# A change to a kernel

A Trainium2 kernel in raw Bass. Each change is traced through the code before it is run; then its result is given, and at the end why.

## The inputs

From the reference program:

~~~python
kernel_name = 'mk_decoder_postln_d2_seqx_r8_df1e29'
~~~

The reference program's inputs, by name, type and shape:

~~~text
x: float32 [1, 1024, 128]
ctx_1024: float32 [1, 6404, 128]
mask_BxS2_ik0: int32 [1, 6404]
L0_attn_W_qkv: float32 [384, 128]
L0_attn_W_out: float32 [128, 128]
L0_xattn_Wq: float32 [128, 128]
L0_xattn_bq: float32 [128]
L0_xattn_Wk: float32 [128, 128]
L0_xattn_bk: float32 [128]
L0_xattn_Wv: float32 [128, 128]
L0_xattn_bv: float32 [128]
L0_xattn_Wo: float32 [128, 128]
L0_xattn_bo: float32 [128]
L0_ffn_Wqkv: float32 [6, 128, 3072]
L0_ffn_q_scale: float32 [6, 64]
L0_ffn_k_scale: float32 [6, 64]
L0_ffn_Wo: float32 [6, 1024, 128]
L0_ffn_ln_g: float32 [6, 128]
L0_ffn_ln_b: float32 [6, 128]
L0_ffn_W1: float32 [6, 128, 682]
L0_ffn_b1: float32 [6, 682]
L0_ffn_W2: float32 [6, 341, 128]
L0_ffn_b2: float32 [6, 128]
L1_attn_qkv_w: float32 [384, 128]
L1_attn_q_norm_w: float32 [8]
L1_attn_q_norm_b: float32 [8]
L1_attn_k_norm_w: float32 [8]
L1_attn_k_norm_b: float32 [8]
L1_attn_proj_w: float32 [128, 128]
L1_attn_proj_b: float32 [128]
L1_xattn_Wq: float32 [128, 1024]
L1_xattn_Wk: float32 [128, 1024]
L1_xattn_Wv: float32 [128, 1024]
L1_xattn_Wo: float32 [1024, 128]
L1_xattn_bo: float32 [128]
L1_ffn_w_gate: float32 [384, 128]
L1_ffn_w_up: float32 [384, 128]
L1_ffn_w_down: float32 [128, 384]
~~~

## The kernel

This version passes the check below. Parts that the changes do not touch are left out, as marked.

~~~python
from contextlib import ExitStack
import numpy as np
import concourse.bass as bass
from concourse import mybir
F32 = mybir.dt.float32
F32R = mybir.dt.float32r
BF16 = mybir.dt.bfloat16
ALU = mybir.AluOpType
ACT = mybir.ActivationFunctionType
AX = mybir.AxisListType
P = 128
T = 1024
D = 128
NTOK = T // P
BANK = 512
EPS = 1e-5
MASKED = -1e30
# ... lines 18 to 21 left out
WIN = 32
LDIM = 64
LHEADS = 16
LINNER = LHEADS * LDIM
LPAIRS = LHEADS // 2
SPAN = P + WIN
# ... lines 28 to 34 left out
class Scope:
    def __init__(self, nc, ctx, tag):
        self.nc, self.ctx, self.tag = nc, ctx, tag
        self.sems = []
        ctx.callback(self.clear_semaphores)
    def clear_semaphores(self):
        if self.sems:
            self.nc.clear_and_free_semaphores(self.sems)
            self.nc.all_engine_barrier()
    def sb(self, name, shape, dt=F32):
        return self.ctx.enter_context(self.nc.sbuf_tensor(f"{self.tag}_{name}", shape, dt))
    def ps(self, name, shape, dt=F32):
        return self.ctx.enter_context(self.nc.psum_tensor(f"{self.tag}_{name}", shape, dt))
    def sem(self, name):
        self.sems.append(self.nc.alloc_semaphore(f"{self.tag}_{name}"))
        return self.sems[-1]
class Norm:
    def __init__(self, s, name, z, out, g, psum, ready, ready_per, work=None):
        self.z, self.out, self.ones, self.eps, self.ident, self.psum = z, out, g.mean_mat, g.eps, g.ident, psum
        self.inv = s.sb(f"{name}_inv", [P, NTOK])
        self.ready, self.ready_per = ready, ready_per
        self.dev, self.sq = work or (s.sb(f"{name}_dev", [P, T]), s.sb(f"{name}_sq", [P, T]))
        self.mean_done = s.sem(f"{name}_mean_done")
        self.dev_done = s.sem(f"{name}_dev_done")
        self.sq_done = s.sem(f"{name}_sq_done")
        self.var_done = s.sem(f"{name}_var_done")
        self.std_done = s.sem(f"{name}_std_done")
        self.inv_done = s.sem(f"{name}_inv_done")
        self.spread_done = s.sem(f"{name}_spread_done")
        self.gain_done = s.sem(f"{name}_gain_done")
        self.done = s.sem(f"{name}_done")
# ... lines 66 to 81 left out
    def vector(self, dve, i=None, gain=None, shift=None):
# ... lines 83 to 87 left out
        if gain is None:
            dve.tensor_tensor(self.out[:], self.dev[:], self.psum[:], ALU.mult).then_inc(self.done, 1)
        else:
            dve.scalar_tensor_tensor(out=self.dev[:], in0=self.dev[:], scalar=gain, in1=self.psum[:],
                                     op0=ALU.mult, op1=ALU.mult).then_inc(self.gain_done, 1)
            dve.wait_ge(self.gain_done, at(i, 1, 1))
            dve.tensor_scalar(self.out[:], self.dev[:], shift, None, ALU.add).then_inc(self.done, 1)
    def scalar(self, act, i=None):
        act.wait_ge(self.dev_done, at(i, 1, 1))
        act.activation(self.sq[:], self.dev[:], ACT.Square).then_inc(self.sq_done, 1)
        act.wait_ge(self.var_done, at(i, 1, 1))
        act.activation(self.inv[:], self.psum[:, 0:NTOK], ACT.Sqrt, bias=self.eps[:, 0:1]).then_inc(self.std_done, 1)
def load_stage(nc, A, g):
    with ExitStack() as ctx:
        s = Scope(nc, ctx, "load")
        loaded = s.sem("loaded")
        block = ctx.enter_context(nc.Block())
        @block.sync
        def _(sp):
            sp.dma_start(g.xT[:], A["xT"]).then_inc(loaded, 16)
# ... lines 108 to 113 left out
def linear_attention_stage(nc, A, g):
    BUCKET = 64
    NB = T // BUCKET
    with ExitStack() as ctx:
# ... lines 118 to 137 left out
        loaded = s.sem("loaded")
# ... lines 139 to 221 left out
        def _(dve):
# ... lines 223 to 229 left out
            for t in range(NTOK):
                dve.wait_ge(kv_done, 2 * (t + 1))
                linked(dve.tensor_reduce(peak[:], heads(qkv_ps[:, t % 2, 0:D]), AX.X, ALU.max))
                dve.tensor_tensor(heads(q[:, t, :]), heads(qkv_ps[:, t % 2, 0:D]),
                                  peak[:].unsqueeze(2).to_broadcast([P, SMALL_HEADS, SMALL_DIM]),
                                  ALU.subtract).then_inc(q_shifted, 1)
# ... lines 236 to 238 left out
                dve.scalar_tensor_tensor(out=heads(q[:, t, :]), in0=heads(q[:, t, :]), scalar=SMALL_DIM ** -0.5,
                                         in1=total[:].unsqueeze(2).to_broadcast([P, SMALL_HEADS, SMALL_DIM]),
                                         op0=ALU.mult, op1=ALU.mult).then_inc(q_done, 1)
# ... lines 242 to 250 left out
            mask = same_head[:].unsqueeze(1).to_broadcast([P, NB, D])
            dve.tensor_tensor(mats[:, :, 0, :], sums[:, :, 0:D], mask, ALU.mult).then_inc(mats_done, 1)
            dve.tensor_tensor(mats[:, :, 1, :], sums[:, :, D:D + 1].to_broadcast([P, NB, D]), mask,
                              ALU.mult).then_inc(mats_done, 1)
            for t in range(NTOK):
# ... lines 256 to 259 left out
                linked(dve.reciprocal(den[:], den[:]))
                dve.tensor_tensor(att[:, t, :], small_ps[:, t % 2, 0:D], den[:], ALU.mult).then_inc(att_done, 1)
# ... lines 262 to 268 stand in the diff
        chunk_list = s.sb("chunk_list", [1, 16], mybir.dt.int32)
        n_active = s.sb("n_active", [1, 1], mybir.dt.int32)
        with ExitStack() as ctx:
            s = Scope(nc, ctx, "lst")
            mask = s.sb("mask", [NCH, BANK], mybir.dt.int32)
            maskf = s.sb("maskf", [NCH, BANK])
            consts = s.sb("consts", [NCH, 2 * NCH + 2])
# ... lines 276 to 280 left out
            loaded, link = s.sem("loaded"), s.sem("link")
            flag_done, place_ps, pick_done, list_ps = (
                s.sem(n) for n in ("flag_done", "place_ps", "pick_done", "list_ps"))
            block = ctx.enter_context(nc.Block())
            @block.sync
            def _(sp):
                sp.dma_start(mask[:], A["mask_rows"]).then_inc(loaded, 16)
                sp.dma_start(consts[:], A["chunk_consts"]).then_inc(loaded, 16)
            @block.tensor
            def _(pe):
                pe.wait_ge(flag_done, 1)
                pe.matmul(small[0:NCH, 0:1], consts[:, 0:NCH], flag[:], start=True, stop=True).then_inc(place_ps, 1)
# ... lines 293 to 297 left out
            def _(dve):
# ... lines 299 to 305 left out
                dve.tensor_scalar(pick[:], consts[:, NCH:2 * NCH], place[:, 0:1], flag[:, 0:1],
                                  ALU.is_equal, ALU.mult).then_inc(pick_done, 1)
# ... lines 308 to 311 left out
                dve.tensor_scalar(n_active[:], small2[0:1, NCH:NCH + 1], 1.0, None, ALU.max)
        count = lambda eng: eng.value_load(n_active[0:1, 0:1], min_val=1, max_val=NCH)
# ... lines 314 to 321 stand in the diff
    NS, NX = 16 * G, 8 * G
    RING = 3
    SCALE = SMALL_DIM ** -0.5
    TAIL = 4
    AHEAD = 11
    cols = lambda h: slice(h * BANK, (h + 1) * BANK)
    rows = lambda r: slice(r * W, (r + 1) * W)
    group = lambda m: (m // G, m % G)
    MAXIMA = [(t, 2 * (1 - pair) + m) for t in range(NTOK) for pair in range(2) for m in range(2)]
    def units_of(i):
        n, k = divmod(i, 16)
        later = (n + 1) if k < AHEAD else (n + 2)
        first = 2 * ((k - AHEAD) % 16)
        out = [("M", *group(later), t, r) for t, r in MAXIMA[first:first + 2]]
# ... lines 336 to 369 left out
    class Turn:
        def __init__(self, a, opening=False):
            self.a, self.opening = a, opening
# ... lines 373 to 388 left out
        def seen(self, u, before=0):
# ... lines 390 to 398 left out
    with ExitStack() as ctx:
# ... lines 400 to 403 left out
        w_o = s.sb("w_o", [P, D])
# ... lines 405 to 413 left out
        hi = s.sb("hi", [P, 2, BANK], F32R)
# ... lines 415 to 438 left out
        S = {n: s.sem(n) for n in names}
        flat = lambda b: sc[:, b:b + 2, :].rearrange("p a b -> p (a b)")
# ... lines 441 to 452 left out
        def source(src, at_, later):
# ... lines 454 to 457 left out
        def _(sp):
            for to, part in ((w_q, "wq"), (w_k, "wk"), (w_v, "wv"), (w_o, "wo"), (bias, "bias"), (bias_v, "bv"),
# ... lines 460 to 462 left out
            if count:
                sp.dma_start(mask_col[:], A["mask_col"]).then_inc(S["loaded"], 16)
                def fetch(n):
                    c, first = chunk(sp, n)
# ... lines 467 to 472 stand in the diff
        @block.tensor
        def _(pe):
            pe.wait_ge(S["loaded"], N_LOADED)
            pe.wait_ge(S["set_up"], 2)
            def body(at_, ahead, steps, units):
                def unit(u):
# ... lines 479 to 482 left out
                    if kind == "Q":
                        last = pe.matmul(to, w_q[:, n, :], q_src[:, cols(arg[0])], start=True, stop=True)
# ... lines 485 to 563 left out
        def _(act):
            act.wait_ge(S["loaded"], N_LOADED)
            act.sem_inc(S["acc_free"], 1)
# ... lines 567 to 614 left out
            act.activation(attT[:], flat(0), ACT.Copy).then_inc(S["attT_done"], 1)
            norm.scalar(act)
        @block.gpsimd
        def _(pool):
# ... lines 619 to 621 left out
                    pool.wait_ge(S["pool_set"], n)
                pool.memset(ap, value).then_inc(S["pool_set"], 1)
# ... lines 624 to 629 stand in the diff
                    mine = o[:, NT * h:NT * h + NT, R * n:R * n + R, :]
                    old = factor[:, n % 2, 0, NT * h:NT * h + NT, :].unsqueeze(3).to_broadcast([P, NT, R, E + 1])
                    pool.wait_ge(S["ring_free"], at_.seen(("O", later, n, h)))
                    pool.tensor_tensor(mine, mine, old, ALU.mult).then_inc(S["o_sum"], 1)
                    pool.wait_ge(S["o_sum"], at_.count(4 * G, 4 * G * later + 2 * k + 1 + O_BASE))
                    pool.tensor_tensor(mine, mine, o_new[:, h, :, :, :], ALU.add).then_inc(S["o_sum"], 1)
            run(pool, body)
        @block.vector
        def _(dve):
# ... lines 639 to 643 left out
            def masked(c):
                dve.wait_ge(S["chunk_in"], c)
                dve.tensor_scalar(extra[:], m_int[:], 0.0, MASKED, ALU.is_equal, ALU.mult).then_inc(S["extra_set"], 1)
            def body(at_, ahead, steps, units):
# ... lines 648 to 711 left out
                for (i, off), here in zip(steps, units):
# ... lines 713 to 716 left out
                    stages = [2 * (k - AHEAD), 2 * (k - AHEAD) + 1] if k in (AHEAD, AHEAD + 1) and at_.has(next_n[0]) else []
# ... lines 718 to 734 left out
def cross_attention_stage(nc, A, g):
# ... lines 736 to 738 left out
    NCH, NT, PER = len(chunks), len(tiles), BANK // P
# ... lines 740 to 748 left out
    NV, V_EARLY = len(groups), len(groups) - 3
    N_SUM = NT - 2
    RING = 9
    class Part:
        def __init__(self, sums, fills, ends, values):
# ... lines 754 to 801 left out
    first = Part(False, True, False, range(NV))
# ... lines 803 to 810 left out
    with ExitStack() as ctx:
# ... lines 812 to 815 left out
        w_o = s.sb("w_o", [P, 2, D])
# ... lines 817 to 838 left out
        S = {n: s.sem(n) for n in names}
# ... lines 840 to 843 left out
        class Where:
            def __init__(self, part, i, head, n, freed, copied):
                self.part, self.i, self.head, self.e = part, i, head, head % 2
                self.n0, self.freed0, self.copied0 = n, freed, copied
# ... lines 848 to 1032 left out
        def _(act):
            def body(at_):
                part, e = at_.part, at_.e
                nxt = 1 - e
                hi = 0
# ... lines 1038 to 1063 left out
                def buffer_free(t):
# ... lines 1065 to 1067 left out
                    elif part is not head_0:
                        held = NT - 1 - (NT - 1 - t) % RING
# ... lines 1070 to 1074 left out
                def weights(n):
# ... lines 1076 to 1082 left out
                for j, (pre, _, _) in enumerate(part.steps):
# ... lines 1084 to 1099 left out
                    for lo, width, n in copies:
                        act.wait_ge(S["hi_done"], at_.heads(NCH + 1, NCH + 1 + n))
                        act.activation(k_h1[0:GROUP, lo:lo + width], k_hl[0:GROUP, lo:lo + width], ACT.Copy)\
                           .then_inc(S["copy_done"], 1)
# ... lines 1104 to 1106 left out
        def _(pool):
# ... lines 1108 to 1113 left out
            pool.sem_inc(S["set_up"], 1)
            def body(at_):
# ... lines 1116 to 1118 left out
                for t in range(1, NT - 1):
# ... lines 1120 to 1123 left out
                    else:
                        pool.wait_ge(S["sum_done"], at_.heads(N_SUM, t - 1))
                        first_in = p_sum[:, e, :]
                    pool.tensor_tensor(p_sum[:, e, :], first_in, p_full[:, at_.buffer(t), :], ALU.add)\
                        .then_inc(S["sum_done"], 1)
                last = tiles[NT - 1][1]
                pool.wait_ge(S["exp_done"], at_.heads(2 * NT, 2 * NT))
                pool.wait_ge(S["sum_done"], at_.heads(N_SUM, N_SUM))
# ... lines 1132 to 1135 left out
        def _(dve):
            dve.memset(ones[:], 1.0).then_inc(S["set_up"], 1)
            dve.sem_inc(S["o_done"], 1)
            dve.wait_ge(S["consts"], 16)
            dve.tensor_scalar(y[:], g.xT[:], bias_o[:, 0:1], None, ALU.add).then_inc(S["y_sum"], 1)
            def body(at_):
                part_, e = at_.part, at_.e
                prev, nxt = 1 - e, 1 - e
                hi = 0
                for step in part_.steps:
                    for l, kind, c, t in [it for items in step for it in items]:
# ... lines 1147 to 1151 left out
                        elif kind == "K":
                            hi += 1
                            dve.wait_ge(S["up_done"], at_.heads(NCH, NCH + hi))
# ... lines 1155 to 1175 left out
                        elif kind == "Y":
# ... lines 1177 to 1181 left out
                            dve.sem_inc(S["ring_free"], 1)
                        if ins is not None:
                            ins.then_inc(S["ring_free"], 1)
                        if kind == "U":
                            dve.wait_ge(S["ring_free"], at_.free_through(l))
                            dve.wait_ge(S["acc_free"], at_.heads(1, 0))
                            dve.tensor_tensor(o[:], o_raw[:], inv[:], ALU.mult).then_inc(S["o_done"], 1)
# ... lines 1189 to 1193 left out
def small_heads_prologue(nc, A, g):
    HD = SMALL_HEADS * 2
    with ExitStack() as ctx:
# ... lines 1197 to 1207 left out
        loaded = s.sem("loaded")
# ... lines 1209 to 1211 left out
        sq_done = s.sem("sq_done")
# ... lines 1213 to 1237 left out
        def _(act):
            act.wait_ge(dev_done, 1)
            act.activation(sq[:], qk[:], ACT.Square).then_inc(sq_done, 1)
# ... lines 1241 to 1243 left out
        def _(dve):
# ... lines 1245 to 1252 left out
            linked(dve.tensor_scalar(mean[:], mean[:], 1.0 / SMALL_DIM, None, ALU.mult))
            dve.tensor_tensor(heads(qk[:]), src, spread(mean[:]), ALU.subtract).then_inc(dev_done, 1)
            dve.wait_ge(sq_done, 1)
# ... lines 1256 to 1258 left out
            linked(dve.tensor_tensor(heads(qk[:]), heads(qk[:]), spread(std[:]), ALU.mult))
            dve.wait_ge(loaded, 48)
            linked(dve.tensor_tensor(qk[:], qk[:], gain[:].unsqueeze(1).to_broadcast([P, NTOK, 2 * D]), ALU.mult))
            dve.tensor_tensor(qk[:], qk[:], shift[:].unsqueeze(1).to_broadcast([P, NTOK, 2 * D]), ALU.add)\
               .then_inc(normed, 1)
            dve.wait_ge(tr_done, 1)
            dve.tensor_copy(g.qnT[:], tr_ps[:, 0:T])
            dve.wait_ge(tr_done, 2)
# ... lines 1267 to 1292 stand in the diff
        sind = s.sb("sind", [P, 2, LINNER])
# ... lines 1294 to 1300 stand in the diff
        peak = s.sb("peak", [P, 4, 4])
        rsum = s.sb("rsum", [P, 4, 4])
# ... lines 1303 to 1305 left out
        att = s.sb("att", [P, LPAIRS, T])
        gate = probs[:].rearrange("p a b c -> p (a b c)")[:, 0:T]
        gate_2 = probs[:].rearrange("p a b c -> p (a b c)")[:, T:2 * T]
        xn_of = lambda h: weights_n[:, h, 0:BANK]
        pr = s.ps("pr", [P, 2 * BANK])
# ... lines 1311 to 1323 stand in the diff
        spare = weights_n[:].rearrange("p a b -> p (a b)")
        rstd = s.sb("rstd", [P, NTOK])
        norm2 = Norm(s, "ln2", gate, g.xT, g, pr, norm_in, 0, work=(spare[:, 0:T], spare[:, T:2 * T]))
        x_in = s.sb("x_in", [P, T])
        NP = LPAIRS
        PR = 4 * NTOK
        UN = NP // 2
        UNITS = UN * NTOK
        TR = 4 + 2 * UN
# ... lines 1333 to 1342 stand in the diff
        gates = (gate[:, half(0)], gate[:, half(1)], gate_2[:, half(0)])
        part_of = {"k": slice(LINNER, 2 * LINNER), "q": slice(0, LINNER), "v": slice(2 * LINNER, 3 * LINNER)}
# ... lines 1345 to 1362 stand in the diff
                                     (2, "w_split", at(i, 3, 5)), ("w_1", "h_ps", at(i, 2 * NH, 2 * NH)),
                                     ("w_2", "y2_ps", at(i, 2, 2)), ("vec", "xs_done", at(i, 2, 4))):
# ... lines 1365 to 1371 stand in the diff
        UNIT_STEPS = ("S", "W", "Tp", "Te", "exp", "Cp", "Ce", "att", "max", "shift", "total", "share", "weigh")
        pe_turns = {"k": -1.372, "q": -1.057, "v": -0.765, "x": -0.482, "Tk0": -0.458, "Tk1": -0.374, "Tq0":
# ... lines 1374 to 1404 left out
        copies = iter(("C" + kind[1:], n) for kind, n in tr_at)
        act_steps = [(x[0], *next(copies)) if x[1][0] == "C" else x for x in act_steps]
# ... lines 1407 to 1411 left out
        assert all(kind[0] != "C" and kind not in ("root", "exp") for kind, _ in act_early)
        assert pe_own.index(("x", NTOK - 1)) < pe_own.index(("Y", 0))
        assert ("k", 0, 1) not in pe_body or pe_body.index(("up", NH, 0)) < pe_body.index(("k", 0, 1))
        assert len(pr_at) == PR and len(tr_at) == TR * NTOK
        kind_at = lambda w, t: 2 * t + 1 - w
# ... lines 1417 to 1423 stand in the diff
                    pe.wait_ge(S["rot_done"], i * (2 * NTOK) + (kind_at(w, t) + 1))
                    if x >= 2:
# ... lines 1426 to 1431 left out
                def product(kind, t):
                    if kind in "qv":
                        n = i * (2 * NTOK) + (kind_at("vq".index(kind), t) + 1)
                        pe.wait_ge(S["sq_done"], n)
                        pe.wait_ge(S["copy_done"], n)
                        pe.wait_ge(S["cos_done"], n)
                    elif t:
                        pe.wait_ge(S["v_done"], i * (2 * NTOK) + 2 * t)
                    if t == 0:
                        pe.wait_ge(S["w_split"], i * 3 + ("kqv".index(kind) + 1))
                    if kind == "k" and t % (NTOK // 2) == 0:
                        pe.wait_ge(S["x_split"], i * 2 + (1 + t // (NTOK // 2)))
                    cols = slice(t * P, (t + 1) * P) if kind == "v" else slice(WIN + t * P, WIN + (t + 1) * P)
                    off = part_of[kind].start
                    for h in range(2):
                        mine = slice(off + h * BANK, off + (h + 1) * BANK)
# ... lines 1448 to 1450 left out
                    last.then_inc(S["pr_ps"], 1)
                def early_values(t):
                    pe.wait_ge(S["v_done"], i * (2 * NTOK) + (2 * t + 1))
# ... lines 1454 to 1458 left out
                    last.then_inc(S["pr_ps"], 1)
                def scores(x):
# ... lines 1461 to 1463 left out
                    if x:
                        pe.wait_ge(S["sub_done"], i * UNITS + x)
# ... lines 1466 to 1487 left out
                def values(x):
# ... lines 1489 to 1492 left out
                    else:
                        pe.wait_ge(S["xs_done"], i * 2 + 2)
                    if u == 0:
                        pe.wait_ge(S["v_done"], i * (2 * NTOK) + (2 * t + 2))
# ... lines 1497 to 1540 left out
                def up(n):
# ... lines 1542 to 1546 left out
                    elif c == 0:
                        pe.wait_ge(loaded["w_1"], i * 16 + 16)
                        pe.wait_ge(S["o_free"], i * UNITS + UNITS)
                    elif c == 1:
                        pe.wait_ge(S["sub_done"], i * UNITS + UNITS)
# ... lines 1552 to 1556 left out
                def down(h):
                    pe.wait_ge(S["h_done"], i * (2 * NH) + (h + 1) * NH)
                    pe.wait_ge(S["mid_done"], i * 2 + 2)
                    pe.wait_ge(loaded["w_2"], i * 16 + 16)
# ... lines 1561 to 1564 left out
                def step(kind, n):
                    if kind == "Y":
                        if n == 0:
                            pe.wait_ge(loaded["w_o"], i * 16 + 16)
                            pe.wait_ge(S["v_done"], i * (2 * NTOK) + 2 * NTOK)
# ... lines 1570 to 1592 left out
                        product(kind, n)
                return step
# ... lines 1595 to 1600 stand in the diff
                    (ahead if later else here)(kind, n)
            last_layer = steps(L - 1)
            for kind, n in pe_own:
                last_layer(kind, n)
# ... lines 1605 to 1611 stand in the diff
                    if t:
                        act.wait_ge(S["add_done"], i * (2 * NTOK) + (kind_at(w, t) - 1))
                    if kind == "square":
                        act.activation(sind[:, w, :], pr[:], ACT.Square).then_inc(S["sq_done"], 1)
                    else:
                        act.activation(qk[:, w, :], pr[:], ACT.Copy).then_inc(S["copy_done"], 1)
# ... lines 1618 to 1622 left out
                def values_out(kind, t):
                    act.wait_ge(S["pr_ps"], i * PR + (pr_at[kind[-1], t] + 1))
                    if kind == "copy_v":
                        if t >= 3:
                            act.wait_ge(S["o_ps"], i * UNITS + UN * (t - 2))
                        act.activation(v[:, t % 3, :], pr[:], ACT.Copy).then_inc(S["v_done"], 1)
                    else:
                        act.activation(v_more[:, t % 3, :, :], pr[:, 0:4 * LDIM].rearrange("p (u e) -> p u e", e=LDIM),
                                       ACT.Copy).then_inc(S["v_done"], 1)
# ... lines 1632 to 1652 left out
                def inverse_root(h):
                    act.wait_ge(S["var_ps"], i * 2 + (h + 1))
                    mine = rstd[:, h * NTOK // 2:(h + 1) * NTOK // 2]
# ... lines 1656 to 1658 left out
                    act.activation(mine, mine, ACT.Exp, scale=-0.5).then_inc(S["rstd_done"], 1)
                def gelu(n):
                    h, c = divmod(n, NH)
                    m = HCH[c][1]
                    act.wait_ge(loaded["vec"], i * 16 + 16)
# ... lines 1664 to 1670 left out
                def step(kind, n):
# ... lines 1672 to 1678 left out
                    elif kind == "exp":
                        act.wait_ge(S["sub_done"], i * UNITS + (n + 1))
# ... lines 1681 to 1708 left out
            for kind, n in act_own:
                last_layer(kind, n)
# ... lines 1711 to 1736 stand in the diff
                    if kind == "add":
                        pool.wait_ge(S["sin_done"], n)
                        pool.wait_ge(S["cos_done"], n)
                        pool.tensor_tensor(cosd[:, w, :], cosd[:, w, :], sind[:, w, :], ALU.add)\
                            .then_inc(S["add_done"], 1)
                        return
                    if t == 0:
                        pool.wait_ge(S["tab_done"], i + 1)
                    pool.wait_ge(S["copy_done"], n)
                    pool.wait_ge(S["ss_done"], n)
                    x4 = lambda ap: ap.rearrange("p (h a e) -> p h a e", a=2, e=LDIM // 2)
                    for a in range(2):
                        tb = tab[:, 2 * w + 1, t, a * 32:(a + 1) * 32].unsqueeze(1).to_broadcast([P, LHEADS, 32])
                        last = pool.tensor_tensor(x4(sind[:, w, :])[:, :, a, :], x4(qk[:, w, :])[:, :, 1 - a, :],
                                                  tb, ALU.mult)
                    last.then_inc(S["sin_done"], 1)
                def step(kind, n):
# ... lines 1754 to 1762 stand in the diff
                            pool.wait_ge(S["tr_ps"], i * (TR * NTOK) + (both(("Tp", n - 4), ("Te", n - 4)) + 1))
                        for lo, first, width in ((0, 0, P), (4 * P, P, WIN)):
                            to = weights_n[:, n % 4, lo:lo + 4 * width].rearrange("p (c k) -> p c k", c=4)
                            last = pool.tensor_tensor(to, probs[:, n % 4, :, first:first + width],
                                                      rinv[:, n % 4, :].unsqueeze(2).to_broadcast([P, 4, width]),
                                                      ALU.mult)
                        last.then_inc(S["p_done"], 1)
                    else:
# ... lines 1771 to 1780 stand in the diff
            with pool.Fori(0, L - 1) as i:
                here, ahead = steps(i), steps(i + 1)
# ... lines 1783 to 1785 left out
            for kind, n in pool_own:
                if kind not in ("tables", "split_w"):
# ... lines 1788 to 1806 stand in the diff
                    if t == 0:
                        dve.wait_ge(S["tab_done"], i + 1)
                    dve.wait_ge(S["copy_done"], i * (2 * NTOK) + (kind_at(w, t) + 1))
                    dve.wait_ge(S["sq_done"], i * (2 * NTOK) + (kind_at(w, t) + 1))
# ... lines 1811 to 1813 left out
                    dve.tensor_tensor(heads(cosd[:, w, :]), heads(pr[:]),
                                      tab[:, 2 * w, t, :].unsqueeze(1).to_broadcast([P, LHEADS, LDIM]), ALU.mult)\
                       .then_inc(S["cos_done"], 1)
                def sum_squares(w, t):
                    dve.wait_ge(S["sq_done"], i * (2 * NTOK) + (kind_at(w, t) + 1))
                    dve.tensor_reduce(squares[:, w, :, 0], heads(sind[:, w, :]), AX.X, ALU.add).then_inc(S["ss_done"], 1)
                def normalise(w, t):
                    dve.wait_ge(S["add_done"], i * (2 * NTOK) + (kind_at(w, t) + 1))
                    dve.wait_ge(S["norm_done"], i * NTOK + (t + 1))
                    dve.tensor_tensor(heads(cosd[:, w, :]), heads(cosd[:, w, :]),
                                      ss[:, w, :].unsqueeze(2).to_broadcast([P, LHEADS, LDIM]), ALU.mult)\
# ... lines 1825 to 1827 left out
                def gain(h):
                    dve.wait_ge(loaded["vec"], i * 16 + 16)
                    dve.wait_ge(S["spread_ps"], i * 2 + (h + 1))
                    dve.scalar_tensor_tensor(out=dev[:], in0=dev[:], scalar=vec[:, 6:7],
                                             in1=pr[:, half(1)], op0=ALU.mult, op1=ALU.mult).then_inc(S["gain_done"], 1)
# ... lines 1833 to 1837 left out
                def gated(n):
# ... lines 1839 to 1841 left out
                    dve.scalar_tensor_tensor(out=att[0:m, c, half(h)], in0=up_ps(c)[0:m, 0, :], scalar=vec[0:m, c:c + 1],
                                             in1=gates[c][0:m], op0=ALU.add, op1=ALU.mult).then_inc(S["h_done"], 1)
                def step(kind, n):
                    lo, hi = n * BANK, (n + 1) * BANK
                    if kind == "mid":
                        dve.wait_ge(S["y_ps"], i * 2 + (n + 1))
                        dve.tensor_tensor(g.xT[:, lo:hi], g.xT[:, lo:hi], pr[:, half(0)], ALU.add).then_inc(S["x_done"], 1)
                    elif kind == "shift_mid":
                        dve.wait_ge(S["x_done"], i * 4 + (n + 1))
                        stop = min(hi + 1, T)
                        first = lo + 1
# ... lines 1853 to 1868 left out
                    elif kind == "shift_x":
                        dve.wait_ge(S["x_done"], i * 4 + (n + 3))
                        first = max(lo, 1)
                        dve.tensor_copy(xs[0:64, WIN + lo:WIN + hi], g.xT[0:64, lo:hi])
                        dve.tensor_copy(xs[64:P, WIN + first:WIN + hi], g.xT[64:P, first - 1:hi - 1])\
                           .then_inc(S["xs_done"], 1)
                    elif kind == "split_hi":
                        dve.wait_ge(S["xs_done"], i * 2 + (n + 3))
                        dve.tensor_copy(xs_hi[:, WIN + lo:WIN + hi], xs[:, WIN + lo:WIN + hi])\
                           .then_inc(S["x_hi_done"], 1)
                    elif kind == "split_lo":
                        dve.wait_ge(S["x_hi_done"], i * 2 + (n + 3))
                        dve.tensor_tensor(xs_lo[:, WIN + lo:WIN + hi], xs[:, WIN + lo:WIN + hi],
                                          xs_hi[:, WIN + lo:WIN + hi].bitcast(F32), ALU.subtract)\
                           .then_inc(S["x_split"], 1)
# ... lines 1884 to 1886 left out
                    elif kind == "shift":
# ... lines 1888 to 1890 left out
                        dve.tensor_tensor(probs[:, n % 4, :, :].rearrange("p (b c) k -> p b c k", b=2), got,
                                          most(n).unsqueeze(3).to_broadcast([P, 2, 2, SPAN]), ALU.add)\
                           .then_inc(S["sub_done"], 1)
                    elif kind == "total":
                        dve.wait_ge(S["exp_done"], i * UNITS + (n + 1))
                        dve.tensor_reduce(rsum[:, n % 4, :], probs[:, n % 4, :, :], AX.X, ALU.add)\
                           .then_inc(S["sum_done"], 1)
                    elif kind == "share":
                        dve.wait_ge(S["sum_done"], i * UNITS + (n + 1))
                        dve.reciprocal(rinv[:, n % 4, :], rsum[:, n % 4, :]).then_inc(S["inv_done"], 1)
                    elif kind == "bound":
# ... lines 1902 to 1904 left out
                        dve.tensor_reduce(ss[:], squares[:], AX.X, ALU.max).then_inc(S["bound_done"], 1)
# ... lines 1906 to 1920 left out
            dve.tensor_tensor(gate, g.xT[:], x_in[:], ALU.add).then_inc(norm_in, 1)
            norm2.vector(dve)
def quantised_stage(nc, A, g):
    NQ = QDIM // P
    with ExitStack() as ctx:
# ... lines 1926 to 1942 left out
        S = {n: s.sem(n) for n in names}
# ... lines 1944 to 1994 left out
        def _(dve):
# ... lines 1996 to 2021 left out
            dve.tensor_tensor(blocks, blocks, spread(blk[:]), ALU.mult).then_inc(S["w_done"], 1)
# ... lines 2023 to 2034 left out
            linked(dve.tensor_tensor(gate[:], gate[:], sig[:], ALU.mult))
            act_qdq(gate[:], gate[:], AX.XY)
            linked(dve.tensor_tensor(gate[:], gate[:], up[:], ALU.mult))
# ... lines 2038 to 2040 left out
            dve.tensor_tensor(z[:], g.xT[:], tr[:], ALU.add).then_inc(S["z_done"], 1)
            norm.vector(dve)
class Globals:
    pass
def decoder(nc, A, stages):
    with ExitStack() as ctx:
        g = Globals()
        s = Scope(nc, ctx, "all")
        g.xT = s.sb("xT", [P, T])
        g.ident = s.sb("ident", [P, P])
        g.mean_mat = s.sb("mean_mat", [P, P])
        g.eps = s.sb("eps", [P, 1])
# ... lines 2053 to 2062 stand in the diff
                g.qnT = s.sb("qnT", [P, T])
                g.knT = s.sb("knT", [P, T])
                small_heads_prologue(nc, A, g)
                small_attention_stage(nc, A, g, "L1_attn", g.qnT, g.knT, g.xT)
        if "E" in stages:
            cross_attention_stage(nc, A, g)
        if "F" in stages:
            quantised_stage(nc, A, g)
        else:
            with ExitStack() as inner:
                s = Scope(nc, inner, "dump")
                stored = s.sem("stored")
                block = inner.enter_context(nc.Block())
                @block.sync
                def _(sp):
                    sp.dma_start(A["outT"], g.xT[:]).then_inc(stored, 16)
                    sp.wait_ge(stored, 16)
def layouts(x):
# ... lines 2081 to 2144 left out
    band = np.where(np.stack([inside & (c >= WIN), inside]), 0.0, MASKED).astype(np.float32)
    a["band"] = np.repeat(band.transpose(1, 0, 2)[:, :, None, :], 2, axis=2)
    L = x["L0_ffn_Wqkv"].shape[0]
# ... lines 2148 to 2151 left out
    vec = np.zeros((L, P, 9), np.float32)
    for n, (lo, m) in enumerate(HCH):
# ... lines 2154 to 2173 left out
    A = {k: nc.dram_tensor(f"in_{k}", v.shape, mybir.dt.from_np(v.dtype), kind="ExternalInput").ap()
         for k, v in arrays.items()}
# ... lines 2176 to 2179 left out
~~~

## The check

Each version is built for the chip and then run in the instruction-level simulator with its race detector on. The run must end, and the outputs must be finite and agree with the reference within bounds. A version can fail by a data race, a semaphore race, a deadlock, NaN or inf, wrong values, a read of memory that it has not written, or a refusal by the build. The simulator fills memory that was never written with NaN and refuses most reads of bytes that still belong to an earlier tile. The race detector takes semaphore waits and drains, with what follows from them, as order. Queue order serves between TensorE's matmuls and transposes, except in the row-tile case below; on another engine it does not order a compute instruction's write after an earlier compute instruction's read, whatever the distance. It also counts as data races, when nothing orders them, two engines on one PSUM bank and 32-partition quadrant, reads included; two matmuls from different row tiles of one tiling mode into one bank and quadrant; and two Pool instructions in which different Q7 cores both read or both write the same 16 partitions, the cores being counted from each operand's start partition. A wait on an engine's compute instruction covers its earlier compute instructions. Most reads of SBUF or PSUM bytes last written under another tensor's name are refused, padding included.

## Change 1, to the kernel above

~~~diff
--- before.py
+++ after.py
@@ -262,7 +262,7 @@
             dve.wait_ge(y_done, 1)
             dve.tensor_tensor(z[:], g.xT[:], norm_ps[:], ALU.add).then_inc(z_done, 1)
             norm.vector(dve)
-def masked_attention_stage(nc, A, g):
+def masked_attention_stage(nc, A, g, held):
     NCH = A["mask_rows"].shape[0]
     with ExitStack() as outer:
         s = Scope(nc, outer, "msk")
@@ -314,8 +314,8 @@
         def chunk(eng, a):
             c = eng.value_load(chunk_list[0:1, bass.ds(a, 1)], min_val=0, max_val=NCH - 1)
             return c, eng.snap(c * BANK)
-        small_attention_stage(nc, A, g, "L0_xattn", g.xT, count=count, chunk=chunk)
-def small_attention_stage(nc, A, g, name, q_src, k_src=None, v_src=None, count=None, chunk=None):
+        small_attention_stage(nc, A, g, "L0_xattn", g.xT, count=count, chunk=chunk, held=held)
+def small_attention_stage(nc, A, g, name, q_src, k_src=None, v_src=None, count=None, chunk=None, held=None):
     G, R, W = 4, 4, P // 4
     E = SMALL_DIM
     NT = BANK // P
@@ -467,6 +467,7 @@
                     sp.dma_start(keys[:], A["ctxT"][:, bass.ds(first, BANK)]).then_inc(S["chunk_in"], 16)
                     sp.dma_start(m_int[:], A["mask_rows"][bass.ds(c, 1), :]).then_inc(S["chunk_in"], 16)
                 fetch(0)
+                held.load(sp)
                 with sp.Fori(0, count(sp)) as a:
                     sp.wait_ge(S["ring_free"], Turn(a).seen(("K", 0, G - 1)))
                     fetch(a + 1)
@@ -624,6 +625,8 @@
             pool.wait_ge(S["pool_set"], len(cells))
             pool.sem_inc(S["set_up"], 1)
             pool.sem_inc(S["o_sum"], O_BASE)
+            if held:
+                held.prepare(pool)
             def body(at_, ahead, steps, units):
                 for _, later, n, h in [u for here in units for u in here if u[0] == "O"]:
                     k = 2 * n + h
@@ -1267,26 +1270,76 @@
             linked(dve.tensor_reduce(kmean[:], tr_ps[:, T:2 * T], AX.X, ALU.add))
             linked(dve.tensor_scalar(kmean[:], kmean[:], 1.0 / T, None, ALU.mult))
             dve.tensor_scalar(g.knT[:], tr_ps[:, T:2 * T], kmean[:, 0:1], None, ALU.subtract)
-def local_stage(nc, A, g):
+class LocalInputs:
+    def __init__(self, nc, A, ctx):
+        s = Scope(nc, ctx, "loc")
+        self.A = A
+        self.w_part = s.sb("w_part", [P, LINNER])
+        self.w_hi = s.sb("w_hi", [P, 3 * LINNER], F32R)
+        self.w_lo = s.sb("w_lo", [P, 3 * LINNER], F32R)
+        self.scales = s.sb("scales", [P, 4, LDIM])
+        self.rope = s.sb("rope", [P, 4, NTOK, LDIM])
+        self.tab = s.sb("tab", [P, 4, NTOK, LDIM])
+        self.band = s.sb("band", [P, 2, 2, SPAN])
+        self.xs = s.sb("xs", [P, WIN + T])
+        self.xs_hi = s.sb("xs_hi", [P, WIN + T], F32R)
+        self.xs_lo = s.sb("xs_lo", [P, WIN + T], F32R)
+        self.kT = s.sb("kT", [P, 3, LPAIRS, SPAN])
+        names = ("consts", "cleared", "w_split", "w_hi_done", "w_seen", "tab_done")
+        self.sems = {n: s.sem(n) for n in names}
+        self.part_loaded = s.sem("w_part_loaded")
+        self.scales_loaded = s.sem("scales_loaded")
+    def part_of(self, n):
+        return slice((1, 0, 2)[n] * LINNER, ((1, 0, 2)[n] + 1) * LINNER)
+    def fetch_part(self, sp, n, layer):
+        source = self.A["L0_ffn_w"][layer].rearrange("o p n -> (o p) n")[:, self.part_of(n)]
+        sp.dma_start(self.w_part[:], source).then_inc(self.part_loaded, 16)
+    def load(self, sp):
+        self.fetch_part(sp, 0, slice(0, 1))
+        sp.dma_start(self.rope[:], self.A["rope"]).then_inc(self.sems["consts"], 16)
+        sp.dma_start(self.band[:], self.A["band"]).then_inc(self.sems["consts"], 16)
+        sp.dma_start(self.scales[:], self.A["L0_ffn_scales"][0:1].rearrange("o p c n -> (o p) c n"))\
+            .then_inc(self.scales_loaded, 16)
+        for n in (1, 2):
+            sp.wait_ge(self.sems["w_split"], n)
+            self.fetch_part(sp, n, slice(0, 1))
+    def split_w(self, pool, i, n):
+        mine = self.part_of(n)
+        pool.wait_ge(self.part_loaded, i * 48 + (16 * n + 16))
+        pool.sem_inc(self.sems["w_seen"], 1)
+        pool.tensor_copy(self.w_hi[:, mine], self.w_part[:]).then_inc(self.sems["w_hi_done"], 1)
+        pool.wait_ge(self.sems["w_hi_done"], i * 3 + (n + 1))
+        pool.tensor_tensor(self.w_lo[:, mine], self.w_part[:], self.w_hi[:, mine].bitcast(F32), ALU.subtract)\
+            .then_inc(self.sems["w_split"], 1)
+    def make_tables(self, pool, scales_before):
+        pool.wait_ge(self.scales_loaded, scales_before + 16)
+        for n in range(4):
+            last = pool.tensor_tensor(self.tab[:, n, :, :], self.rope[:, n, :, :],
+                                      self.scales[:, n, :].unsqueeze(1).to_broadcast([P, NTOK, LDIM]), ALU.mult)
+        last.then_inc(self.sems["tab_done"], 1)
+    def prepare(self, pool):
+        pool.memset(self.xs[:], 0.0).then_inc(self.sems["cleared"], 1)
+        pool.memset(self.xs_hi[:].bitcast(F32), 0.0).then_inc(self.sems["cleared"], 1)
+        pool.memset(self.xs_lo[:].bitcast(F32), 0.0).then_inc(self.sems["cleared"], 1)
+        pool.memset(self.kT[:], 0.0).then_inc(self.sems["cleared"], 1)
+        self.split_w(pool, 0, 0)
+        pool.wait_ge(self.sems["consts"], 32)
+        self.make_tables(pool, 0)
+        self.split_w(pool, 0, 1)
+        self.split_w(pool, 0, 2)
+def local_stage(nc, A, g, held):
     L = A["L0_ffn_w"].shape[0]
     with ExitStack() as ctx:
         s = Scope(nc, ctx, "loc")
-        w_part = s.sb("w_part", [P, LINNER])
+        w_part, w_hi, w_lo, scales, rope, tab, band = (held.w_part, held.w_hi, held.w_lo, held.scales, held.rope,
+                                                       held.tab, held.band)
+        xs, xs_hi, xs_lo, kT = held.xs, held.xs_hi, held.xs_lo, held.kT
         w_o = s.sb("w_o", [P, LPAIRS, D])
         w_1 = s.sb("w_1", [P, 2 * HID])
         w_2 = s.sb("w_2", [P, len(HCH), D])
         vec = s.sb("vec", [P, 9])
-        scales = s.sb("scales", [P, 4, LDIM])
-        rope = s.sb("rope", [P, 4, NTOK, LDIM])
-        tab = s.sb("tab", [P, 4, NTOK, LDIM])
-        band = s.sb("band", [P, 2, 2, SPAN])
         band_bf = s.sb("band_bf", [P, 2, 2, SPAN], BF16)
         ident_bf = s.sb("ident_bf", [P, P], BF16)
-        xs = s.sb("xs", [P, WIN + T])
-        w_hi = s.sb("w_hi", [P, 3 * LINNER], F32R)
-        w_lo = s.sb("w_lo", [P, 3 * LINNER], F32R)
-        xs_hi = s.sb("xs_hi", [P, WIN + T], F32R)
-        xs_lo = s.sb("xs_lo", [P, WIN + T], F32R)
         v = s.sb("v", [P, 3, LINNER])
         qk = s.sb("qk", [P, 2, LINNER])
         cosd = s.sb("cosd", [P, 2, LINNER])
@@ -1294,7 +1347,6 @@
         squares = s.sb("squares", [P, 2, LHEADS, 2])
         ss = s.sb("ss", [P, 2, LHEADS])
         qT = s.sb("qT", [P, 2, LPAIRS, P])
-        kT = s.sb("kT", [P, 3, LPAIRS, SPAN])
         probs = s.sb("probs", [P, 4, 4, SPAN])
         weights_n = s.sb("weights_n", [P, 4, 4 * SPAN])
         v_more = s.sb("v_more", [P, 3, 4, LDIM])
@@ -1311,13 +1363,13 @@
         out_ps = s.ps("out_ps", [P, 2, BANK])
         tr = s.ps("tr", [P, 2, BANK])
         sc = s.ps("sc", [P, 2, BANK])
-        names = ("consts", "setup", "xs_done", "tab_done", "pr_ps", "copy_done", "v_done", "sq_done", "sub_done", "add_done", "sum_done",
+        names = ("setup", "xs_done", "pr_ps", "copy_done", "v_done", "sq_done", "sub_done", "add_done", "sum_done",
                  "ss_done", "log_done", "bound_done", "norm_done", "qk_done", "cos_done", "sin_done", "rot_done", "tr_ps", "tr_free",
                  "s_ps", "max_done", "exp_done", "inv_done", "p_done", "o_ps", "o_free", "y_ps", "x_done", "mid_done",
                  "mean_ps", "dev_done", "dev_sq_done", "var_ps", "log_var_done", "rstd_done", "spread_ps", "gain_done",
                  "xn_done", "h_ps", "gate_done", "h_done", "y2_ps",
-                 "w_split", "w_hi_done", "w_turn", "w_seen", "x_hi_done", "x_split")
-        S = {n: s.sem(n) for n in names}
+                 "w_turn", "x_hi_done", "x_split")
+        S = {**{n: s.sem(n) for n in names}, **held.sems}
         norm_in = s.sem("norm_in")
         dev = s.sb("dev", [P, BANK])
         dev_sq = s.sb("dev_sq", [P, BANK])
@@ -1333,10 +1385,10 @@
         NH = len(HCH)
         head_of = (0, 2, 1, 3)
         flat, split = "o p n -> (o p) n", "o p c n -> (o p) c n"
-        weights = {"w_part": (w_part, "L0_ffn_w", flat), "w_1": (w_1, "L0_ffn_w1", flat),
+        weights = {"w_1": (w_1, "L0_ffn_w1", flat),
                    "w_o": (w_o, "L0_ffn_wo", split), "w_2": (w_2, "L0_ffn_w2", split),
                    "vec": (vec, "L0_ffn_vec", flat), "scales": (scales, "L0_ffn_scales", split)}
-        loaded = {name: s.sem(name + "_loaded") for name in weights}
+        loaded = {name: held.scales_loaded if name == "scales" else s.sem(name + "_loaded") for name in weights}
         whole = lambda ap: ap.rearrange("p a b -> p (a b)")
         half = lambda h: slice(h * BANK, (h + 1) * BANK)
         up_ps = lambda c: (out_ps, sc, tr)[c]
@@ -1345,18 +1397,9 @@
         block = ctx.enter_context(nc.Block())
         @block.sync
         def _(sp):
-            sp.dma_start(rope[:], A["rope"]).then_inc(S["consts"], 16)
-            sp.dma_start(band[:], A["band"]).then_inc(S["consts"], 16)
-            def fetch_part(n, layer):
-                source = A["L0_ffn_w"][layer].rearrange(flat)[:, part_of["kqv"[n]]]
-                sp.dma_start(w_part[:], source).then_inc(loaded["w_part"], 16)
-            fetch_part(0, slice(0, 1))
-            for name in ("scales", "w_o", "w_1", "w_2", "vec"):
+            for name in ("w_o", "w_1", "w_2", "vec"):
                 to, source, view = weights[name]
                 sp.dma_start(to[:], A[source][0:1].rearrange(view)).then_inc(loaded[name], 16)
-            for n in (1, 2):
-                sp.wait_ge(S["w_split"], n)
-                fetch_part(n, slice(0, 1))
             with sp.Fori(0, L - 1) as i:
                 for name, sem, c in (("scales", "tab_done", at(i, 1, 1)), (0, "pr_ps", at(i, PR, PR)),
                                      (1, "w_split", at(i, 3, 4)), ("w_o", "y_ps", at(i, 2, 2)),
@@ -1365,7 +1408,7 @@
                     sp.wait_ge(S[sem], c)
                     if sem in ("pr_ps", "w_split"):
                         sp.sem_inc(S["w_turn"], 1)
-                        fetch_part(name, bass.ds(i + 1, 1))
+                        held.fetch_part(sp, name, bass.ds(i + 1, 1))
                         continue
                     to, source, view = weights[name]
                     sp.dma_start(to[:], A[source][bass.ds(i + 1, 1)].rearrange(view)).then_inc(loaded[name], 16)
@@ -1417,7 +1460,7 @@
         both = lambda a, b: max(tr_at[a], tr_at[b])
         @block.tensor
         def _(pe):
-            pe.wait_ge(S["setup"], 4)
+            pe.wait_ge(S["cleared"], 4)
             def steps(i):
                 def rotated(w, t, b):
                     x = tr_at["T" + "qk"[w] + "01"[b], t]
@@ -1595,6 +1638,7 @@
             opening = steps(0)
             for kind, n in pe_early:
                 opening(kind, n)
+            pe.wait_ge(S["setup"], 2)
             with pe.Fori(0, L - 1) as i:
                 here, ahead = steps(i), steps(i + 1)
                 for kind, n, later in pe_body:
@@ -1605,7 +1649,7 @@
             norm2.tensor(pe)
         @block.scalar
         def _(act):
-            act.wait_ge(S["setup"], 4)
+            act.wait_ge(S["cleared"], 4)
             def steps(i):
                 def projected(kind, w, t):
                     act.wait_ge(S["pr_ps"], i * PR + (pr_at["qk"[w], t] + 1))
@@ -1711,26 +1755,6 @@
             norm2.scalar(act)
         @block.gpsimd
         def _(pool):
-            pool.memset(xs[:], 0.0)
-            pool.memset(xs_hi[:].bitcast(F32), 0.0)
-            pool.memset(xs_lo[:].bitcast(F32), 0.0).then_inc(S["setup"], 1)
-            pool.memset(kT[:], 0.0).then_inc(S["setup"], 1)
-            pool.wait_ge(S["consts"], 32)
-            pool.wait_ge(S["setup"], 4)
-            def split_w(i, n):
-                mine = part_of["kqv"[n]]
-                pool.wait_ge(loaded["w_part"], i * 48 + (16 * n + 16))
-                pool.sem_inc(S["w_seen"], 1)
-                pool.tensor_copy(w_hi[:, mine], w_part[:]).then_inc(S["w_hi_done"], 1)
-                pool.wait_ge(S["w_hi_done"], i * 3 + (n + 1))
-                pool.tensor_tensor(w_lo[:, mine], w_part[:], w_hi[:, mine].bitcast(F32), ALU.subtract)\
-                    .then_inc(S["w_split"], 1)
-            def make_tables(scales_before):
-                pool.wait_ge(loaded["scales"], scales_before + 16)
-                for n in range(4):
-                    last = pool.tensor_tensor(tab[:, n, :, :], rope[:, n, :, :],
-                                              scales[:, n, :].unsqueeze(1).to_broadcast([P, NTOK, LDIM]), ALU.mult)
-                last.then_inc(S["tab_done"], 1)
             def steps(i):
                 def rotate(kind, w, t):
                     n = i * (2 * NTOK) + (kind_at(w, t) + 1)
@@ -1754,9 +1778,9 @@
                     if kind == "tables":
                         pool.wait_ge(S["add_done"], i * (2 * NTOK) + 2 * NTOK)
                         pool.wait_ge(S["cos_done"], i * (2 * NTOK) + 2 * NTOK)
-                        make_tables(i * 16 + 16)
+                        held.make_tables(pool, i * 16 + 16)
                     elif kind == "split_w":
-                        split_w(i + 1, n)
+                        held.split_w(pool, i + 1, n)
                     elif kind == "weigh":
                         pool.wait_ge(S["inv_done"], i * UNITS + (n + 1))
                         if n >= 4:
@@ -1771,10 +1795,6 @@
                         what, of = kind.split("_")
                         rotate(what, "qk".index(of), n)
                 return step
-            split_w(0, 0)
-            make_tables(0)
-            split_w(0, 1)
-            split_w(0, 2)
             opening = steps(0)
             for kind, n in pool_early:
                 opening(kind, n)
@@ -1788,19 +1808,22 @@
                     last_layer(kind, n)
         @block.vector
         def _(dve):
+            dve.wait_ge(S["cleared"], 4)
+            for h in range(2):
+                lo, hi = h * BANK, (h + 1) * BANK
+                first = max(lo, 1)
+                dve.tensor_copy(xs[0:64, WIN + lo:WIN + hi], g.xT[0:64, lo:hi])
+                dve.tensor_copy(xs[64:P, WIN + first:WIN + hi], g.xT[64:P, first - 1:hi - 1]).then_inc(S["xs_done"], 1)
+                dve.wait_ge(S["xs_done"], h + 1)
+                dve.tensor_copy(xs_hi[:, WIN + lo:WIN + hi], xs[:, WIN + lo:WIN + hi]).then_inc(S["x_hi_done"], 1)
+                dve.wait_ge(S["x_hi_done"], h + 1)
+                dve.tensor_tensor(xs_lo[:, WIN + lo:WIN + hi], xs[:, WIN + lo:WIN + hi],
+                                  xs_hi[:, WIN + lo:WIN + hi].bitcast(F32), ALU.subtract).then_inc(S["x_split"], 1)
+            dve.memset(squares[:, :, :, 1:2], 1e-24)
             dve.wait_ge(S["consts"], 32)
             dve.tensor_copy(band_bf[:], band[:]).then_inc(S["setup"], 1)
             dve.tensor_copy(ident_bf[:], g.ident[:])
-            dve.memset(squares[:, :, :, 1:2], 1e-24)
             dve.tensor_copy(x_in[:], g.xT[:]).then_inc(S["setup"], 1)
-            dve.wait_ge(S["setup"], 4)
-            dve.tensor_copy(xs[0:64, WIN:WIN + T], g.xT[0:64, :])
-            dve.tensor_copy(xs[64:P, WIN + 1:WIN + T], g.xT[64:P, 0:T - 1]).then_inc(S["xs_done"], 2)
-            dve.wait_ge(S["xs_done"], 2)
-            dve.tensor_copy(xs_hi[:, WIN:], xs[:, WIN:]).then_inc(S["x_hi_done"], 2)
-            dve.wait_ge(S["x_hi_done"], 2)
-            dve.tensor_tensor(xs_lo[:, WIN:], xs[:, WIN:], xs_hi[:, WIN:].bitcast(F32), ALU.subtract)\
-               .then_inc(S["x_split"], 2)
             def steps(i):
                 heads = lambda ap: ap.rearrange("p (h e) -> p h e", e=LDIM)
                 def times_cos(w, t):
@@ -2053,10 +2076,10 @@
         load_stage(nc, A, g)
         if "A" in stages:
             linear_attention_stage(nc, A, g)
-        if "B" in stages:
-            masked_attention_stage(nc, A, g)
-        if "C" in stages:
-            local_stage(nc, A, g)
+        with ExitStack() as inner:
+            held = LocalInputs(nc, A, inner)
+            masked_attention_stage(nc, A, g, held)
+            local_stage(nc, A, g, held)
         if "D" in stages:
             with ExitStack() as inner:
                 s = Scope(nc, inner, "mid")
~~~

### Trace

1. The diff, in order.
- `masked_attention_stage` and `small_attention_stage` gain `held`.
- SP of the masked block: `held.load(sp)` after `fetch(0)`.
- Pool of the masked block: `held.prepare(pool)` before `body`.
- New `LocalInputs`: eleven SBUF tensors, semaphores `consts, cleared, w_split, w_hi_done, w_seen, tab_done`, `part_loaded`, `scales_loaded`.
- `local_stage` takes those tensors from `held`; its `S` merges `held.sems`; `w_part` leaves `weights`; `loaded["scales"]` becomes `held.scales_loaded`.
- SP of the local block drops the first loads and the two later part fetches.
- PE and ACT wait `cleared >= 4` in place of `setup >= 4`; PE adds `setup >= 2` after `pe_early`.
- Pool loses the memsets, the `consts` and `setup` waits, and the opening splits and tables.
- DVE builds `xs`, `xs_hi`, `xs_lo` in two halves and sets `squares` earlier; its own `setup` wait goes.
- `decoder` allocates `LocalInputs` around both stages.

2. Names and lifetimes. Both scopes use the tag "loc". The held tensors (`w_part`, `w_hi`, `w_lo`, `scales`, `rope`, `tab`, `band`, `xs`, `xs_hi`, `xs_lo`, `kT`) are each removed from the local list, so no printed name repeats. `w_part_loaded` is made only in `LocalInputs`, because `weights` has no `w_part`; `scales_loaded` is made once, in `LocalInputs`, and the conditional in `loaded` takes that one. The held `clear_semaphores` callback sits on `inner`, which closes after `local_stage`. The masked scopes clear only their own lists, so `w_split = 3` survives into the local block.

3. Space. Bytes per partition held: 4096 + 2·12288 + 1024 + 2·8192 + 2560 + 3·4224 + 15360 = 76672. In the local stage the set is the same as before. In the masked stage these 76672 bytes are new, and most of that stage's allocations are in left-out lines, so the total cannot be formed. The Trainium skill's SBUF page gives about 208 KiB usable, leaving roughly 133 KiB for `g` and the attention stage. This remains open but is not a shown fault.

4. Can SP and Pool block each other in the masked block? SP issues part 0, rope, band and scales without a wait, then waits `w_split >= 1`. Pool has passed `pool_set`, whose increments are its own memsets, and runs four held memsets. `split_w(0,0)` waits `part_loaded >= 16`, supplied by part 0. Its copy gives `w_hi_done = 1`, its subtract `w_split = 1`. Pool then waits `consts >= 32` (rope plus band) and `scales_loaded >= 16`, all issued. SP sends part 1 (`part_loaded` 32), Pool splits, `w_split = 2`, SP sends part 2 (48), `w_split = 3`. SP goes on to its `Fori`. Nothing Pool waits for in `prepare` comes from PE, ACT or DVE. `set_up` is incremented before `prepare`, so the other engines are not held at their opening wait. Pool's late start only delays `o_sum`. No cycle.

5. Are the `w_part` refills ordered? For parts 0 and 1 the subtract is the last reader of `w_part`; it increments `w_split`, and SP waits on that before the next DMA. The copy before it is covered by `w_hi_done >= n+1`. The DMA page warns against two DMAs in flight on one semaphore: `part_loaded` never has two, and `consts` is waited only at the full 32. Closed. The slices (1, 0, 2) match `part_of["kqv"[n]]`.

6. `held` in the other call. `L1_attn` passes no `held`, so `if held` skips `prepare`; `held.load(sp)` lies under `if count:`, also unset there. Closed.

7. Is `tab` readable in the local block? `times_cos` and `rotate` at t = 0 wait `tab_done >= i+1`; the first layer finds 1. The next tables wait `add_done` and `cos_done` at 16(i+1), then `scales_loaded >= 16i+32`. SP reloads scales for i = 0 after `tab_done >= 1`: 16 becomes 32. Counts unchanged.

8. Later weight splits. `held.split_w(pool, i+1, n)` for i = 0, n = 0 waits `part_loaded >= 64`: 48 from the first stage and 16 from the loop. The loop's part 0 follows `pr_ps >= PR`, which is after PE's reads of the old halves. `w_split` waits 4 and 5 follow from 3. Semaphores and values match.

9. Cleared buffers. Four memsets each increment `cleared`. PE, ACT and DVE each wait 4 before touching `xs*` or `kT`. Pool's local instructions have no printed access to those buffers. Is the border right? `xs[64:P, WIN]` and the first WIN columns stay zero from the memset, and `xs_hi[:, WIN]` copies that zero. Closed.

10. Halves on DVE. h = 0: columns WIN..WIN+511 for the lower partitions; the upper get WIN+1..WIN+511 from `xT[0:511]`. `xs_done = 1` is waited and covers both copies. Then `x_hi_done = 1`, waited, then the subtract gives `x_split = 1`. h = 1: `first = 512`, the upper get WIN+512..WIN+1023 from `xT[511:1023]`; semaphores reach 2. The union equals the old copy. Totals of 2 agree with `xs_done` waits of `i*2+2` and with `n+3` in `split_hi`.

11. Could PE read a half too early? Product k at t = 0 waits `x_split >= 1`; t = 3 reads WIN+384..WIN+511, inside half 0. t = 4 waits 2. Product v at t = 4 reads columns 512..639, which need half 1. The `pe_turns` place k at -1.372 and v at -0.765, so k at t = 4 comes first on PE's queue. The exact list is in left-out lines, but later layers already use this same two-step `x_split`.

12. The shrunken `setup`. It now counts `band_bf` (1) and `x_in` (2); the latter covers `ident_bf`. Does `pe_early` read the bf16 tensors before the wait? Its contents are left out. The printed assertion bars copies "C" and `exp` from `act_early`, and scores need copied `qT` and `kT`, which suggests that "S" is not early. Nothing printed shows an early read.

13. DVE's removed self-wait. `mid` writes `g.xT`, which `x_in` and the `xs` copies read; queue order does not serve there. `mid` waits `y_ps`, produced by PE after its `setup >= 2` wait, in the loop or after it. That wait is met only when the `x_in` copy is finished, and it covers the earlier reads. For `squares[..., 1:2]`, the `bound` reduce also reads the sums; its waits are in left-out lines, but `ss_done` comes from a later DVE instruction than the memset, so any wait on it covers the memset. The final read of `x_in` is behind the same chain.

14. ACT's weaker wait. Printed ACT steps read `pr`, `sind`, `qk` and `rstd`, each behind its own semaphore; none reads `band_bf`, `ident_bf` or `squares`. Pool's printed local steps wait on `copy_done`, `ss_done`, `sin_done`, `cos_done` or `inv_done` before reading what other engines wrote.

15. Weighing. Deadlock, counts and buffer ownership close on printed lines. What remains are the masked stage's space and the contents of `pe_early`, neither shown to fail. The riskiest new access is PE's read of the bf16 band and identity, closed for the loop by `pe.wait_ge(S["setup"], 2)`; next is DVE's overwrite of `g.xT`, closed through `y_ps` by the same line. The forecast is a pass.

Verdict before the run: it passes the check (chance of passing: 82 in 100).

### Result

The version passed the check.

## Why change 1 passed

A near version deadlocked:

~~~text
DeadlockException: Deadlock detected!
simulate(): machine quiescent with 6 timeline(s) still parked — deadlock:
  The program has branches, so an instruction said to be still to come may never run.
  Core 0: ACT is stuck at I-6836 (EventSemaphore, just before kernel.py:1659): loc_setup (Sem108) is 2 and must be >= 4. Everything found on this core that adds to it has run; DVE I-9073 (TensorCopy, kernel.py:1826) is the last in program order.
[cut]
~~~

From that version to this one:

~~~diff
--- before.py
+++ after.py
@@ -1650,5 +1650,5 @@
         @block.scalar
         def _(act):
-            act.wait_ge(S["setup"], 4)
+            act.wait_ge(S["cleared"], 4)
             def steps(i):
                 def projected(kind, w, t):
~~~

The rule comes from the code and the message: a wait must ask for a count that its remaining increments can reach. Before the change, `setup` reached 4, with two increments from Pool's memsets (`xs_lo`, `kT`) and two from DVE (`band_bf`, `x_in`). The memsets now add to `cleared`, four times in `prepare`, so `setup` ends at 2.

The easiest place to break was a wait left at the old total. The near version kept `act.wait_ge(S["setup"], 4)` on ACT. Its message reports ACT stuck because `loc_setup` "is 2 and must be >= 4", with everything found that adds to it already run. The passing version has `act.wait_ge(S["cleared"], 4)` there, and Pool reaches that count in the earlier block. `cleared` belongs to `LocalInputs`, whose scope stays open through `local_stage`, so the value is still there.

The other waits match their totals. PE and DVE wait for `cleared` at 4. Before its loop PE waits for `setup` at 2, which DVE's `x_in` copy supplies and which also covers the earlier `ident_bf` copy. DVE's own wait for `setup` at 4 is gone.

On a chip. No chip run of this version is shown, and a pass in the simulator leaves that open.

The trace in hindsight. The forecast was right. Steps 9 and 12 decided it: they count `cleared` to 4 and `setup` to 2, which meets every printed wait on either.

Step 14 is false where it says "Printed ACT steps read `pr`, `sind`, `qk` and `rstd`". In `projected`, ACT reads `pr` and writes `sind` and `qk`. Its conclusion that none reads `band_bf`, `ident_bf` or `squares` survives.

The 76672 bytes of step 3 recount correctly. The pass settles its open space doubt, and step 12's doubt about early bf16 reads as far as the simulator checks. Step 12 rested on the left-out step lists, and step 11 took PE's order from `pe_turns` without the lists.

To carry over. When increments move from one semaphore to another, list every engine's waits on the old one and recount its new total, since one threshold left above the new total parks that engine for ever.
